# A change to a kernel

A Trainium2 kernel in Tile for eight cores. Each change is traced through the code before it is run; then its result is given, and at the end why.

## The inputs

From the reference program:

~~~python
kernel_name = 'mk_adaln_ffn_d1_seqx_r4_7fd389'
~~~

The reference program's inputs, by name, type and shape, before any split over the cores:

~~~text
x: bfloat16 [16, 256, 512]
cond_2048: bfloat16 [16, 512]
L0_cond_Wq: bfloat16 [256, 256]
L0_cond_Wk: bfloat16 [256, 256]
L0_cond_Wv: bfloat16 [256, 256]
L0_cond_b: bfloat16 [1]
L0_ffn_w_gate_up: bfloat16 [4096, 512]
L0_ffn_w_proj: bfloat16 [512, 2048]
~~~

## The kernel

This version passes the check below.

~~~python
import concourse.tile as tile
import concourse.bass as bass
from concourse import mybir
from concourse.masks import make_identity
BF = mybir.dt.bfloat16
F32 = mybir.dt.float32
I32 = mybir.dt.int32
U16 = mybir.dt.uint16
AF = mybir.ActivationFunctionType
ALU = mybir.AluOpType
AX = mybir.AxisListType
GROUP = [list(range(8))]
EPS = 1.1920928955078125e-07
SAFE = 300.0
def input_shard_spec():
    c = ("core_a", "core_b", "hbm")
    return {
        "x": (c, None, None),
        "cond_2048": (c, None),
        "L0_ffn_w_gate_up": (c, None),
        "L0_ffn_w_proj": (None, c),
    }
def kernel(tc, ins, outs):
    nc = tc.nc
    out = outs[0]
    x, cond = ins["x"], ins["cond_2048"]
    with tc.sbuf_pool(name="cs", bufs=1) as cs, \
         tc.sbuf_pool(name="wk", bufs=2) as wk, \
         tc.psum_pool(name="ps3", bufs=1) as ps3, \
         tc.psum_pool(name="ps1", bufs=2) as ps1, \
         tc.psum_pool(name="psV", bufs=1) as psV, \
         tc.psum_pool(name="psG", bufs=2) as psG, \
         tc.manual_schedule():
        wqkv = cs.tile([128, 3, 2, 256], BF, name="wqkv")
        xt = cs.tile([128, 4, 512], BF, name="xt")
        wg = cs.tile([128, 3072], BF, name="wg")
        mr = cs.tile([2, 512], BF, name="mr")
        xr = x[:, :, :].rearrange("b (k p) t -> p b k t", p=128)
        wsrc = ins["L0_ffn_w_gate_up"][:, :].rearrange("(a p) d -> p a d", p=128)
        wdst = wg[:, 0:2048].rearrange("p (a d) -> p a d", a=4)
        nc.scalar.dma_start(out=wqkv[:, 1, 0], in_=ins["L0_cond_Wk"][0:128, :])
        nc.scalar.dma_start(out=mr[:], in_=cond[:, :])
        nc.sync.dma_start(out=wqkv[:, 0, 0], in_=ins["L0_cond_Wq"][0:128, :])
        nc.sync.dma_start(out=xt[:, 0:2], in_=xr[:, 0])
        nc.sync.dma_start(out=wdst[:, 0:2], in_=wsrc[:, 0:2])
        for i, n in enumerate(("L0_cond_Wq", "L0_cond_Wk")):
            nc.sync.dma_start(out=wqkv[:, i, 1], in_=ins[n][128:256, :])
        nc.sync.dma_start(out=wqkv[:, 2], in_=ins["L0_cond_Wv"][:, :].rearrange("(a p) c -> p a c", p=128))
        nc.sync.dma_start(out=wdst[:, 2:4], in_=wsrc[:, 2:4])
        nc.sync.dma_start(out=xt[:, 2:4], in_=xr[:, 1])
        nc.sync.dma_start(out=wg[:, 2048:3072].rearrange("p (a d) -> p a d", a=4),
                          in_=ins["L0_ffn_w_proj"][:, :].rearrange("(a p) d -> p a d", p=128))
        warm = cs.tile([128, 512], BF, name="warm")
        nc.vector.memset(warm[:], 0.0)
        one = cs.tile([128, 1], F32, name="one")
        nc.vector.memset(one[:], 1.0)
        ones_bf = cs.tile([128, 1], BF, name="ones_bf")
        nc.vector.memset(ones_bf[:], 1.0)
        mhalf = cs.tile([128, 1], F32, name="mhalf")
        nc.vector.memset(mhalf[:], -0.5)
        tdum = cs.tile([128, 1], F32, name="tdum")
        nc.scalar.activation(tdum[:], one[:], AF.Exp)
        ident = cs.tile([128, 128], BF, name="ident")
        make_identity(nc, ident[:])
        pidx = cs.tile([128, 1], I32, name="pidx")
        nc.gpsimd.iota(pidx[:], pattern=[[0, 1]], base=0, channel_multiplier=1)
        jidx = cs.tile([128, 128], I32, name="jidx")
        nc.gpsimd.iota(jidx[:], pattern=[[1, 128]], base=0, channel_multiplier=0)
        ph = cs.tile([128, 1], I32, name="ph")
        nc.vector.tensor_scalar(ph[:], pidx[:], 4, None, op0=ALU.arith_shift_right)
        par = cs.tile([128, 1], I32, name="par")
        nc.vector.tensor_scalar(par[:], ph[:], 1, None, op0=ALU.bitwise_and)
        jh = cs.tile([128, 128], I32, name="jh")
        nc.vector.tensor_scalar(jh[:], jidx[:], 4, None, op0=ALU.arith_shift_right)
        phf = cs.tile([128, 1], F32, name="phf")
        nc.vector.tensor_copy(phf[:], ph[:])
        eo = cs.tile([128, 2], F32, name="eo")
        nc.vector.tensor_scalar(eo[:, 0:1], par[:], 0, None, op0=ALU.is_equal)
        nc.vector.tensor_scalar(eo[:, 1:2], par[:], 1, None, op0=ALU.is_equal)
        bdiag = cs.tile([128, 128], F32, name="bdiag")
        nc.vector.tensor_scalar(bdiag[:], jh[:], phf[:, 0:1], None, op0=ALU.is_equal)
        b64 = cs.tile([128, 128], BF, name="b64")
        nc.vector.memset(b64[:], 0.0)
        nc.vector.memset(b64[0:64, 0:64], 1.0)
        nc.vector.memset(b64[64:128, 64:128], 1.0)
        ones2 = cs.tile([2, 128], BF, name="ones2")
        nc.vector.memset(ones2[:], 1.0)
        wps = ps3.tile([128, 3, 512], F32, name="wps", tag="t3")
        for _ in range(7):
            nc.tensor.matmul(wps[:, 0], warm[:, 0:128], warm[:], start=True, stop=True)
        def warm_pe(n, pool, tag):
            d = pool.tile([128, 512], F32, name="warmps", tag=tag)
            for _ in range(n):
                nc.tensor.matmul(d[:], warm[:, 0:128], warm[:], start=True, stop=True)
        wT = cs.tile([128, 3, 2, 256], BF, name="wT")
        def wtrans(parts, pool, tag, copy):
            tp = pool.tile([128, len(parts), 2, 128], BF, name="tp", tag=tag)
            for n, (i, ob) in enumerate(parts):
                for cb in range(2):
                    nc.tensor.transpose(tp[:, n, cb], wqkv[:, i, ob, cb * 128:(cb + 1) * 128], ident[:])
            (i, ob), (j, ob2) = parts[0], parts[-1]
            if i == j:
                dst = wT[:, i].rearrange("p c (o f) -> p o c f", o=2)[:, ob:ob2 + 1]
            else:
                dst = wT[:, i:j + 1, :, ob * 128:(ob + 1) * 128]
            if copy is nc.scalar:
                nc.scalar.copy(dst, tp[:])
            else:
                copy.tensor_copy(dst, tp[:])
        mcol = cs.tile([128, 10], F32, name="mcol")
        eff = cs.tile([2, 512], BF, name="eff")
        gd = cs.tile([2, 2], BF, name="gd")
        def mask_a():
            a0 = cs.tile([2, 512], F32, name="a0")
            am = cs.tile([2, 1], F32, name="am")
            gv = cs.tile([2, 1], F32, name="gv")
            nc.vector.tensor_scalar(a0[:], mr[:], -1.0, 1.0, op0=ALU.mult, op1=ALU.add)
            nc.vector.tensor_reduce(out=am[:], in_=a0[:], op=ALU.min, axis=AX.X)
            nc.vector.tensor_scalar(eff[:], a0[:], am[:, 0:1], None, op0=ALU.is_equal)
            nc.vector.tensor_scalar(gv[:], am[:], 0.0, None, op0=ALU.is_equal)
            nc.vector.tensor_scalar(gd[:], ident[0:2, 0:2], gv[:, 0:1], None, op0=ALU.mult)
        def mask_b():
            mps = psV.tile([128, 10], F32, name="mps", tag="v")
            for kb in range(4):
                nc.tensor.matmul(mps[:, 2 * kb:2 * kb + 2], eff[:, kb * 128:(kb + 1) * 128], ident[0:2, 0:2],
                                 start=True, stop=True)
            nc.tensor.matmul(mps[:, 8:10], ones2[:], gd[:], start=True, stop=True)
            nc.scalar.copy(mcol[:], mps[:])
        qs, ks, vs, yT = {}, {}, {}, {}
        BV = dict(pool=psV, tag="v")
        BG = dict(pool=psG, tag="g")
        qst = {}
        def qk_mm(c, i, pool=psG, tag="g"):
            b, ob = divmod(c, 2)
            osl = slice(ob * 128, ob * 128 + 128)
            qp = pool.tile([128, 512], F32, name="qk"[i] + "p", tag=tag)
            for cb in range(2):
                nc.tensor.matmul(qp[:], wT[:, i, cb, osl], xt[:, 2 * b + cb], start=cb == 0, stop=cb == 1)
            return qp
        def gate(c, qm, km, dst, mid=None):
            qk = wk.tile([128, 1], F32, name="qk")
            nc.vector.tensor_mul(qk[:], qm[:], km)
            if mid:
                mid()
            bp = psV.tile([128, 1], F32, name="bp", tag="v")
            nc.tensor.matmul(bp[:], bdiag[:], qk[:], start=True, stop=True)
            nc.vector.scalar_tensor_tensor(dst[:], bp[:].broadcast_to([128, 2]), SAFE, eo[:],
                                           op0=ALU.is_le, op1=ALU.mult)
        def rmax(out, in_):
            nc.vector.tensor_reduce(out=out, in_=in_, op=ALU.max, axis=AX.X, apply_absolute_value=True)
        def gq(c):
            return mcol[:, 8 + c // 2:9 + c // 2]
        def q_part(c, bank):
            qp = qk_mm(c, 0, **bank)
            qs[c] = cs.tile([128, 512], BF, name=f"qt{c}")
            nc.vector.tensor_copy(qs[c][:], qp[:])
        kps = {}
        def k_mm(c, bank):
            kps[c] = qk_mm(c, 1, **bank)
        def k_evac(c):
            kp = kps[c]
            kr = wk.tile([128, 512], BF, name="kr")
            nc.vector.tensor_scalar(kr[:], kp[:], gq(c), None, op0=ALU.mult)
            qst.setdefault(c, {})["kr"] = kr
        def k_part(c, bank):
            k_mm(c, bank)
            k_evac(c)
        def q_max(c):
            qm = wk.tile([128, 1], F32, name="qm")
            rmax(qm[:], qs[c][:])
            qst.setdefault(c, {})["qm"] = qm
        def k_max(c):
            km = wk.tile([128, 1], F32, name="km")
            rmax(km[:], qst[c]["kr"][:])
            qst[c]["km"] = km
        def qkv_b(c, mid=None):
            kr, qm, km = (qst[c][n] for n in ("kr", "qm", "km"))
            g = wk.tile([128, 2], F32, name="g")
            gate(c, qm, km[:], g, mid)
            ke = cs.tile([128, 2, 512], BF, name=f"ke{c}")
            for p in range(2):
                nc.vector.tensor_scalar(ke[:, p], kr[:], g[:, p:p + 1], None, op0=ALU.mult)
            ks[c] = ke
        def qkv_first():
            qp = qk_mm(0, 0)
            kp = qk_mm(0, 1)
            mask_b()
            qt = cs.tile([128, 512], BF, name="qt0")
            kr = wk.tile([128, 512], BF, name="kr")
            qm = wk.tile([128, 1], F32, name="qm")
            km = wk.tile([128, 1], F32, name="km")
            rmax(qm[:], qp[:])
            rmax(km[:], kp[:])
            nc.scalar.copy(qt[:], qp[:])
            nc.scalar.activation(kr[:], kp[:], AF.Copy, scale=gq(0))
            qs[0], qst[0] = qt, dict(kr=kr, qm=qm, km=km)
        def vproj(b, h, pool=psG, tag="g"):
            if h == 0:
                va = cs.tile([128, 4, 16, 17], BF, name=f"va{b}")
                vs[b] = va
                nc.gpsimd.tensor_copy(va[:, :, :, 16],
                                      mcol[:, b:8:2].unsqueeze(2).broadcast_to([128, 4, 16]))
            va = vs[b]
            vp = pool.tile([128, 2, 16, 16], F32, name="vp", tag=tag)
            for j in range(2):
                tb = 2 * h + j
                for cb in range(2):
                    nc.tensor.matmul(vp[:, j].rearrange("p a d -> p (a d)"),
                                     xt[:, 2 * b + cb, tb * 128:(tb + 1) * 128], wT[:, 2, cb],
                                     start=cb == 0, stop=cb == 1)
            nc.vector.tensor_tensor(va[:, 2 * h:2 * h + 2, :, 0:16], vp[:],
                                    mcol[:, 4 * h + b:4 * h + b + 3:2].unsqueeze(2).unsqueeze(3)
                                    .broadcast_to([128, 2, 16, 16]), op=ALU.mult)
        sc, pt = {}, {}
        def scores(k):
            c, pr, kb = k // 8, (k % 8) // 4, k % 4
            t3 = ps3.tile([128, 3, 512], F32, name="t3")
            t1 = ps1.tile([128, 512], F32, name="t1")
            for i in range(4):
                r = 32 * i
                nc.tensor.matmul(t3[:, i] if i < 3 else t1[:], ks[c][r:r + 32, pr, kb * 128:(kb + 1) * 128],
                                 qs[c][r:r + 32], start=True, stop=True)
            sc[k] = (t3, t1)
        def exp_a(k):
            p = wk.tile([128, 4, 512], BF, name="p", bufs=9)
            nc.scalar.activation(p[:, 0:3], sc[k][0][:], AF.Exp, scale=0.25)
            pt[k] = p
        def exp_b(k):
            nc.scalar.activation(pt[k][:, 3], sc[k][1][:], AF.Exp, scale=0.25)
        pvt = {}
        def pv_head(c, pr, i):
            b, ob = divmod(c, 2)
            if i == 0:
                pvt[c, pr] = psV.tile([128, 4, 4, 17], F32, name="pv", tag="v")
            pv = pvt[c, pr]
            k0 = 8 * c + 4 * pr
            for qb in range(4):
                for kb in range(4):
                    nc.tensor.matmul(pv[:, qb, i], pt[k0 + kb][:, i, qb * 128:(qb + 1) * 128],
                                     vs[b][:, kb, 8 * ob + 2 * i + pr], start=kb == 0, stop=kb == 3)
            if i == 3:
                if pr == 0:
                    yT[c] = cs.tile([128, 4, 2, 64], BF, name=f"y{c}")
                y = yT[c]
                rc = wk.tile([128, 4, 4], F32, name="rc")
                nc.vector.reciprocal(rc[:], pv[:, :, :, 16])
                nc.vector.tensor_tensor(y[:, :, pr].rearrange("p q (h d) -> p q h d", d=16),
                                        pv[:, :, :, 0:16], rc[:].unsqueeze(3).broadcast_to([128, 4, 4, 16]),
                                        op=ALU.mult)
        WA = [cs.tile([128, 8, 1024], BF, name=f"WA{i}") for i in range(3)]
        wst = {}
        def w_load(i, evac, pool=psG, tag="g"):
            tp = pool.tile([128, 1024], BF, name="tpw", tag=tag)
            for j in range(8):
                if i < 2:
                    src = wg[:, (2 * i + j % 2) * 512 + (j // 2) * 128:][:, 0:128]
                else:
                    src = wg[:, 2048 + (j % 4) * 256 + (j // 4) * 128:][:, 0:128]
                nc.tensor.transpose(tp[:, j * 128:(j + 1) * 128], src, ident[:])
            raw = wk.tile([128, 1024], BF, name="wraw")
            ab = wk.tile([128, 1024], BF, name="wabs")
            wst[i] = [raw, ab]
            if evac == "act":
                nc.scalar.copy(raw[:], tp[:])
            else:
                nc.vector.tensor_copy(raw[:], tp[:])
                w_abs(i)
        def w_abs(i):
            raw, ab = wst[i]
            nc.vector.tensor_scalar(ab[:].bitcast(U16), raw[:].bitcast(U16), 0x7FFF, None, op0=ALU.bitwise_and)
        def w_scale(i, j, pool=psG, tag="g"):
            raw, ab = wst[i][0:2]
            if j == 0:
                wst[i].append(wk.tile([128, 1024], BF, name="whalf"))
            half = wst[i][2]
            sp = pool.tile([128, 512], F32, name="sp", tag=tag)
            nc.tensor.matmul(sp[:], b64[:], ab[:, j * 512:(j + 1) * 512], start=True, stop=True)
            nc.vector.tensor_scalar(half[:, j * 512:(j + 1) * 512], sp[:], 1.0 / 128.0, 0.5e-8,
                                    op0=ALU.mult, op1=ALU.max)
        def w_gt(i):
            raw, ab, half = wst[i]
            nc.vector.tensor_tensor(ab[:], ab[:], half[:], op=ALU.is_gt)
        def w_sign(i):
            raw, ab, half = wst[i]
            nc.vector.tensor_scalar(raw[:].bitcast(U16), raw[:].bitcast(U16), 0x8000, None, op0=ALU.bitwise_and)
            nc.vector.tensor_tensor(raw[:].bitcast(U16), raw[:].bitcast(U16), half[:].bitcast(U16),
                                    op=ALU.bitwise_or)
        def w_send(i, eng):
            raw, ab, half = wst[i]
            mine = cs.tile([128, 1024], BF, name=f"mine{i}")
            eng.tensor_tensor(mine[:], raw[:], ab[:], op=ALU.mult)
            with tc.collective(replica_groups=GROUP, shared_outs=[WA[i][:]], sems=1) as cc:
                inc = cc.remote_dma_broadcast_einops(WA[i][:], mine[:], remote_sem=cc.sems[0],
                                                     repeat="R p f -> S p R f")
                cc.wait_inc(cc.sems[0], inc, acquire=[WA[i][:]])
        hT, h2T, gut = {}, {}, {}
        HBS = ((0, 1, 4, 5), (8, 9, 12, 13), (2, 3, 6, 7), (10, 11, 14, 15))
        def gu_mm(hc, u, tail=False):
            c, pr = divmod(hc, 2)
            if pr == 0 and u == 0:
                hT[c] = wk.tile([128, 16, 128], BF, name="h")
                h2T[c] = wk.tile([128, 16, 128], BF, name="h2")
            if tail and u % 2:
                gt = ps1.tile([128, 512], F32, name="gu1", tag="t1")
            else:
                gt = psG.tile([128, 512], F32, name="gu", tag="g")
            gu = gt[:].rearrange("p (a f) -> p a f", a=8)
            ysl = yT[c][:, :, pr]
            for i in range(8):
                hb = HBS[u][i % 4]
                r = hb // 4 + (4 if i >= 4 else 0)
                wv = WA[(hb % 4) // 2][:, r].rearrange("p (k f) -> p k f", k=4)
                for kb in range(4):
                    nc.tensor.matmul(gu[:, i], wv[:, kb, (hb % 2) * 128:(hb % 2) * 128 + 128], ysl[:, kb],
                                     start=kb == 0, stop=kb == 3)
            gut[hc, u] = gu
        def gu_act(hc, u, last=False):
            c, pr = divmod(hc, 2)
            gu = gut[hc, u]
            th = wk.tile([128, 4, 64], BF, name="tanh", bufs=3)
            nc.scalar.activation(th[:], gu[:, 0:4], AF.Tanh)
            sl = wk.tile([128, 4, 64], BF, name="sl", bufs=3)
            nc.vector.scalar_tensor_tensor(sl[:], th[:], 1.0, gu[:, 0:4], op0=ALU.add, op1=ALU.mult)
            hd = hT[c][:, 4 * u:4 * u + 4].rearrange("p j (i e d) -> p j i e d", e=2, d=16)[:, :, :, pr]
            h2d = h2T[c][:, 4 * u:4 * u + 4].rearrange("p j (i e d) -> p j i e d", e=2, d=16)[:, :, :, pr]
            nc.vector.tensor_tensor(hd, sl[:].rearrange("p j (i d) -> p j i d", d=16),
                                    gu[:, 4:8].rearrange("p j (i d) -> p j i d", d=16), op=ALU.mult)
            (nc.vector if last else nc.gpsimd).tensor_tensor(h2d, hd, hd, op=ALU.mult)
        ppt, invt, sst = {}, {}, {}
        def sumsq(c, lo=0, hi=16, tail=False):
            if lo == 0:
                sst[c] = (ps1 if tail else psV).tile([128, 1], F32, name="ss", tag="t1" if tail else "v")
            ss = sst[c]
            for hb in range(lo, hi):
                nc.tensor.matmul(ss[:], h2T[c][:, hb], ones_bf[:], start=hb == 0, stop=hb == 15)
            if hi == 16:
                v = wk.tile([128, 1], F32, name="v")
                nc.vector.tensor_scalar(v[:], ss[:], 0.25 / 2048.0, EPS / 16.0, op0=ALU.mult, op1=ALU.add)
                inv = wk.tile([128, 1], F32, name="inv")
                nc.gpsimd.tensor_tensor(inv[:], v[:], mhalf[:], op=ALU.pow)
                invt[c] = inv
        def proj(c, lo, hi, d0, d1, pool=None, tag="v"):
            if lo == 0 and (c, d0) not in ppt:
                ppt[c, d0] = (pool or psV).tile([128, d1 - d0], F32, name="pp", tag=tag)[:]
            for j in range(lo, hi):
                hb = HBS[j // 4][j % 4]
                o = (hb % 2) * 512
                nc.tensor.matmul(ppt[c, d0], hT[c][:, j], WA[2][:, hb // 2, o + d0:o + d1],
                                 start=j == 0, stop=j == 15)
        ot = {}
        def scale_res(c, d0, d1):
            if c not in ot:
                ot[c] = cs.tile([128, 512], BF, name=f"o{c}")
            nc.vector.scalar_tensor_tensor(ot[c][:, d0:d1], ppt[c, d0], invt[c][:, 0:1], xt[:, c, d0:d1],
                                           op0=ALU.mult, op1=ALU.add)
        def projq(c, q):
            proj(c, 0, 16, q * 128, q * 128 + 128)
            scale_res(c, q * 128, q * 128 + 128)
        def send(c, d0=0, d1=512):
            b, ob = divmod(c, 2)
            every = cs.tile([128, 8, d1 - d0], BF, name=f"every{c}_{d0}")
            with tc.collective(replica_groups=GROUP, shared_outs=[every[:]], sems=1) as cc:
                inc = cc.remote_dma_broadcast_einops(every[:], ot[c][:, d0:d1], remote_sem=cc.sems[0],
                                                     repeat="R p f -> S p R f")
                cc.wait_inc(cc.sems[0], inc, acquire=[every[:]])
            dst = out[:, ob * 128:(ob + 1) * 128, d0:d1].rearrange("(r b) p t -> b p r t", b=2)
            nc.sync.dma_start(out=dst[b], in_=every[:])
        mask_a()
        wtrans([(0, 0)], psG, "g", nc.scalar)
        wtrans([(1, 0)], psG, "g", nc.scalar)
        for _ in range(2):
            nc.tensor.matmul(wps[:, 1], warm[:, 0:128], warm[:], start=True, stop=True)
        qkv_first()
        w_load(0, "act")
        qkv_b(0, lambda: wtrans([(0, 1), (1, 1)], ps1, "t1", nc.vector))
        wtrans([(2, 0), (2, 1)], ps1, "t1", nc.scalar)
        scores(0)
        w_abs(0)
        w_scale(0, 0)
        w_scale(0, 1)
        fill = {k: [] for k in range(64)}
        post = {k: [] for k in range(64)}
        def at(k, fn, *a, **kw):
            fill[k].append((fn, a, kw))
        at(1, warm_pe, 2, **BV)
        at(2, warm_pe, 2, **BV)
        at(4, warm_pe, 2, **BG)
        at(0, w_gt, 0)
        at(0, w_sign, 0)
        at(0, w_send, 0, nc.vector)
        at(0, vproj, 0, 0)
        at(0, vproj, 0, 1)
        at(1, w_load, 1, "dve")
        at(2, w_scale, 1, 0)
        at(2, w_scale, 1, 1)
        at(2, w_gt, 1)
        at(2, w_sign, 1)
        at(2, w_send, 1, nc.vector)
        at(3, q_part, 1, BG)
        at(3, k_mm, 1, BG)
        at(4, k_evac, 1)
        at(4, q_max, 1)
        at(4, k_max, 1)
        at(6, w_load, 2, "dve", **BV)
        at(7, w_scale, 2, 0, **BV)
        at(9, w_scale, 2, 1, **BV)
        at(9, w_gt, 2)
        at(10, k_part, 2, BV)
        at(10, w_sign, 2)
        at(10, w_send, 2, nc.vector)
        at(11, vproj, 1, 0, **BV)
        at(11, q_max, 2)
        at(12, k_max, 2)
        at(13, vproj, 1, 1, **BV)
        at(15, q_part, 3, BV)
        at(16, q_max, 3)
        at(19, k_part, 3, BV)
        at(19, k_max, 3)
        for c in range(2):
            at(8 * c + 14, sumsq, c)
        at(30, sumsq, 2)
        bg = {k: fill[k] for k in fill}
        fill = {k: [] for k in range(64)}
        for hc in range(8):
            c, pr = divmod(hc, 2)
            at(4 * hc + 4, pv_head, c, pr, 2)
            at(4 * hc + 4, pv_head, c, pr, 3)
        for k in range(40):
            fill[k].extend(bg[k])
        late = []
        for hc in range(8):
            for u in range(4):
                k = 4 * hc + 5 + u
                if k < 32:
                    at(k, gu_mm, hc, u)
                    post[k + 1].append((hc, u))
                else:
                    late.append((hc, u))
        for c, k in ((1, 5), (2, 12), (3, 20)):
            at(k, qkv_b, c)
        at(9, q_part, 2, BV)
        for c in range(3):
            for q, k in enumerate((14, 17, 18, 21)):
                if 8 * c + k < 32:
                    at(8 * c + k, projq, c, q)
            if c < 2:
                at(8 * c + 21, send, c)
        for hc in range(8):
            c, pr = divmod(hc, 2)
            at(4 * hc + 3, pv_head, c, pr, 0)
            at(4 * hc + 3, pv_head, c, pr, 1)
        for k in range(32):
            exp_a(k)
            for cu in post[k]:
                gu_act(*cu)
            exp_b(k)
            if k < 31:
                scores(k + 1)
            for fn, a, kw in fill[k]:
                fn(*a, **kw)
        for cu in post[32]:
            gu_act(*cu)
        for fn, a, kw in fill[32]:
            fn(*a, **kw)
        for q in range(1, 4):
            pool, tag = ((psG, "g"), (ps1, "t1"), (psV, "v"))[q - 1]
            proj(2, 0, 16, q * 128, q * 128 + 128, pool, tag)
            scale_res(2, q * 128, q * 128 + 128)
        send(2)
        prev = None
        for j, (hc, u) in enumerate(late):
            gu_mm(hc, u, tail=True)
            if prev:
                gu_act(*prev)
            prev = (hc, u)
        gu_act(*prev, last=True)
        proj(3, 0, 12, 0, 256)
        sumsq(3, 0, 12, tail=True)
        sumsq(3, 12, 16, tail=True)
        proj(3, 12, 16, 0, 256)
        scale_res(3, 0, 256)
        send(3, 0, 256)
        proj(3, 0, 16, 256, 512, pool=psG, tag="g")
        scale_res(3, 256, 512)
        send(3, 256, 512)
~~~

## The check

Each version is built for the chip and then run in the instruction-level simulator with its race detector on. The run must end, and the outputs must be finite and agree with the reference within bounds. A version can fail by a data race, a semaphore race, a deadlock, NaN or inf, wrong values, a read of memory that it has not written, or a refusal by the build. The simulator fills memory that was never written with NaN and refuses most reads of bytes that still belong to an earlier tile. Tile gives a tile its slot at its first write; tiles of one tag take their slots in the order in which the code first writes them, while other ready work may be reordered; a deadlock over slots is found when the kernel is built.

## Change 1, to the kernel above

~~~diff
--- before.py
+++ after.py
@@ -85,6 +85,8 @@
         nc.vector.memset(b64[64:128, 64:128], 1.0)
         ones2 = cs.tile([2, 128], BF, name="ones2")
         nc.vector.memset(ones2[:], 1.0)
+        idf2 = cs.tile([2, 2], F32, name="idf2")
+        nc.vector.tensor_copy(idf2[:], ident[0:2, 0:2])
         wps = ps3.tile([128, 3, 512], F32, name="wps", tag="t3")
         for _ in range(7):
             nc.tensor.matmul(wps[:, 0], warm[:, 0:128], warm[:], start=True, stop=True)
@@ -129,7 +131,7 @@
         qs, ks, vs, yT = {}, {}, {}, {}
         BV = dict(pool=psV, tag="v")
         BG = dict(pool=psG, tag="g")
-        qst = {}
+        qst, gs, unsafe = {}, {}, {}
         def qk_mm(c, i, pool=psG, tag="g"):
             b, ob = divmod(c, 2)
             osl = slice(ob * 128, ob * 128 + 128)
@@ -175,7 +177,8 @@
             qst[c]["km"] = km
         def qkv_b(c, mid=None):
             kr, qm, km = (qst[c][n] for n in ("kr", "qm", "km"))
-            g = wk.tile([128, 2], F32, name="g")
+            g = cs.tile([128, 2], F32, name=f"g{c}")
+            gs[c] = g
             gate(c, qm, km[:], g, mid)
             ke = cs.tile([128, 2, 512], BF, name=f"ke{c}")
             for p in range(2):
@@ -194,6 +197,12 @@
             nc.scalar.copy(qt[:], qp[:])
             nc.scalar.activation(kr[:], kp[:], AF.Copy, scale=gq(0))
             qs[0], qst[0] = qt, dict(kr=kr, qm=qm, km=km)
+        def flag(c):
+            n = psV.tile([1, 1], F32, name="nsafe", tag="v")
+            for j in range(4):
+                nc.tensor.matmul(n[:], gs[c + j // 2][:, j % 2:j % 2 + 1], one[:], start=j == 0, stop=j == 3)
+            unsafe[c] = cs.tile([1, 1], I32, name=f"unsafe{c}")
+            nc.vector.tensor_scalar(unsafe[c][:], n[:], 255.5, None, op0=ALU.is_lt)
         def vproj(b, h, pool=psG, tag="g"):
             if h == 0:
                 va = cs.tile([128, 4, 16, 17], BF, name=f"va{b}")
@@ -247,6 +256,43 @@
                 nc.vector.tensor_tensor(y[:, :, pr].rearrange("p q (h d) -> p q h d", d=16),
                                         pv[:, :, :, 0:16], rc[:].unsqueeze(3).broadcast_to([128, 4, 4, 16]),
                                         op=ALU.mult)
+        def exact_attention(c):
+            b, ob = divmod(c, 2)
+            kp = qk_mm(c, 1, **BV)
+            mx = wk.tile([128, 4, 512], BF, name="mx", tag="p", bufs=9)
+            kx, qh, px, pxt = (mx[:, n] for n in range(4))
+            nc.vector.tensor_scalar(kx, kp[:], gq(c), None, op0=ALU.mult)
+            bias = wk.tile([2, 512], BF, name="bias", bufs=1)
+            nc.vector.tensor_scalar(bias[:], eff[:], -1.0, 1e30, op0=ALU.add, op1=ALU.mult)
+            sel = wk.tile([2, 128], BF, name="sel", bufs=1)
+            nc.vector.tensor_scalar(sel[:], ones2[:], idf2[:, b:b + 1], None, op0=ALU.mult)
+            for h in range(8):
+                i, pr = divmod(h, 2)
+                nc.vector.tensor_scalar(qh, qs[c][:], bdiag[:, 16 * h:16 * h + 1], None, op0=ALU.mult)
+                for qb in range(4):
+                    sp = psV.tile([128, 512], F32, name="sx", tag="v")
+                    nc.tensor.matmul(sp[:], qh[:, qb * 128:(qb + 1) * 128], kx, start=True, stop=False)
+                    nc.tensor.matmul(sp[:], sel[:], bias[:], start=False, stop=True)
+                    nm = wk.tile([128, 1], F32, name="nm", bufs=1)
+                    nc.vector.tensor_reduce(out=nm[:], in_=sp[:], op=ALU.max, axis=AX.X)
+                    nc.vector.tensor_scalar(nm[:], nm[:], -0.25, None, op0=ALU.mult)
+                    nc.scalar.activation(px, sp[:], AF.Exp, bias=nm[:, 0:1], scale=0.25)
+                    tp = psV.tile([128, 4, 128], BF, name="pxt", tag="v")
+                    for kb in range(4):
+                        nc.tensor.transpose(tp[:, kb], px[:, kb * 128:(kb + 1) * 128], ident[:])
+                    nc.vector.tensor_copy(pxt, tp[:].rearrange("p k q -> p (k q)"))
+                    pv = psV.tile([128, 17], F32, name="pvx", tag="v")
+                    for kb in range(4):
+                        nc.tensor.matmul(pv[:], pxt[:, kb * 128:(kb + 1) * 128], vs[b][:, kb, 8 * ob + h], start=kb == 0, stop=kb == 3)
+                    rc = wk.tile([128, 1], F32, name="rcx", bufs=1)
+                    nc.vector.reciprocal(rc[:], pv[:, 16:17])
+                    nc.vector.tensor_scalar(yT[c][:, qb, pr, 16 * i:16 * i + 16], pv[:, 0:16], rc[:, 0:1], None,
+                                            op0=ALU.mult)
+        def exact_ffn(c, parts):
+            for pr in parts:
+                for u in range(4):
+                    gu_mm(2 * c + pr, u, bank=BV)
+                    gu_act(2 * c + pr, u)
         WA = [cs.tile([128, 8, 1024], BF, name=f"WA{i}") for i in range(3)]
         wst = {}
         def w_load(i, evac, pool=psG, tag="g"):
@@ -295,12 +341,14 @@
                 cc.wait_inc(cc.sems[0], inc, acquire=[WA[i][:]])
         hT, h2T, gut = {}, {}, {}
         HBS = ((0, 1, 4, 5), (8, 9, 12, 13), (2, 3, 6, 7), (10, 11, 14, 15))
-        def gu_mm(hc, u, tail=False):
+        def gu_mm(hc, u, tail=False, bank=None):
             c, pr = divmod(hc, 2)
-            if pr == 0 and u == 0:
+            if pr == 0 and u == 0 and c not in hT:
                 hT[c] = wk.tile([128, 16, 128], BF, name="h")
                 h2T[c] = wk.tile([128, 16, 128], BF, name="h2")
-            if tail and u % 2:
+            if bank:
+                gt = bank["pool"].tile([128, 512], F32, name="gux", tag=bank["tag"])
+            elif tail and u % 2:
                 gt = ps1.tile([128, 512], F32, name="gu1", tag="t1")
             else:
                 gt = psG.tile([128, 512], F32, name="gu", tag="g")
@@ -438,13 +486,37 @@
                     late.append((hc, u))
         for c, k in ((1, 5), (2, 12), (3, 20)):
             at(k, qkv_b, c)
+            if c != 2:
+                at(k + 1, flag, c - 1)
         at(9, q_part, 2, BV)
         for c in range(3):
             for q, k in enumerate((14, 17, 18, 21)):
                 if 8 * c + k < 32:
                     at(8 * c + k, projq, c, q)
-            if c < 2:
-                at(8 * c + 21, send, c)
+        def exact01():
+            with tc.If(nc.values_load(unsafe[0][0:1, 0:1], min_val=0, max_val=1) == 1):
+                for c in range(2):
+                    for d in (hT, h2T):
+                        hx = wk.tile([128, 4, 512], BF, name="hx", tag="p", bufs=9)
+                        d[c] = hx[:].rearrange("p a (b t) -> p (a b) t", b=4)
+                    exact_attention(c)
+                    exact_ffn(c, (0, 1))
+                    sumsq(c)
+                    for q in range(4):
+                        del ppt[c, 128 * q]
+                        projq(c, q)
+            send(0)
+            send(1)
+        def exact23():
+            with tc.If(nc.values_load(unsafe[2][0:1, 0:1], min_val=0, max_val=1) == 1):
+                exact_attention(2)
+                exact_ffn(2, (0, 1))
+                sumsq(2)
+                del ppt[2, 0]
+                projq(2, 0)
+                exact_attention(3)
+                exact_ffn(3, (0,))
+        at(29, exact01)
         for hc in range(8):
             c, pr = divmod(hc, 2)
             at(4 * hc + 3, pv_head, c, pr, 0)
@@ -462,6 +534,7 @@
             gu_act(*cu)
         for fn, a, kw in fill[32]:
             fn(*a, **kw)
+        exact23()
         for q in range(1, 4):
             pool, tag = ((psG, "g"), (ps1, "t1"), (psV, "v"))[q - 1]
             proj(2, 0, 16, q * 128, q * 128 + 128, pool, tag)
~~~

### Trace

1. The diff in order.
 - `idf2`: a [2,2] F32 copy of an `ident` corner.
 - `gs`, `unsafe`: new dicts. `g` moves from the rotating pool to `cs`, one tile per c.
 - `flag(c)`: a psV "v" tile [1,1], four matmuls, and an I32 flag.
 - `exact_attention`, `exact_ffn`: use psV "v", tag "p" tiles, and new `bias`, `sel`, `nm`, `rcx`.
 - `gu_mm`: gains `bank`, and allocates `h`/`h2` only when c is not in `hT`.
 - Schedule: `flag` at 6 and 21. `send(0)` and `send(1)` move into `exact01` at 29. `exact23` runs after fill[32]. Both hold a `tc.If`.

2. Flag arithmetic. `at(k + 1, flag, c - 1)` gives flag(0) at 6 and flag(2) at 21. `qkv_b(1)` runs at 5 and `qkv_b(3)` at 20, so gs[0..1] and gs[2..3] are written first. Each g has one of its two columns at 1 per safe partition, because `eo` splits on parity. The sum over two c is 256 when all are safe. `n < 255.5` then yields 0, otherwise 1. The operands are F32 in SBUF with a PSUM output, one group with start at j=0 and stop at j=3. The flag is written before both loads.

3. Is psV with one slot overcommitted? `pv` lives from fill[4hc+3] to the head of fill[4hc+4]. In fill[3] its calls are appended last, and in fill[4] the closing heads come first. flag at 6 and at 21 lies outside both windows. For exact01 at 29, hc=6 closes at 28 and hc=7 opens at 31. exact23 follows fill[32], where hc=7 closes. Inside the blocks the order is `sx`, `pxt`, `pvx`; `sx` is last read by the exp before `pxt` is written, `pxt` is copied out before `pvx`, and `pvx` is read before the next `sx`. No cycle forms.

4. Does tag "p" run short? At k=29 the unconsumed p tiles are 28 and 29. exact01 adds two hx and one mx per c, six in all. That makes 8 of 9. After it, k=30 and 31 take one free slot and slots released by the block. exact23 takes two mx tiles when every p is spent. This closes by count.

5. Space, added since the pool is nearly full. The `cs` tiles of the old code come to 136794 bytes per partition: WA 49152, every* 32768, ke 8192, wg 6144, mine 6144, va 4352, xt, qt, y and o at 4096 each, wqkv and wT at 3072 each, and the rest smaller. `wk` comes to 70840: p 36864, h and h2 16384, the w tiles 12288, tanh and sl 3072, kr 2048, and small ones. The sum is 207634. The Trainium skill's SBUF page leaves about 208 KiB, 212992 bytes. The additions are `bias` 1024, `sel` 256, and some tiny tiles, about 1350 before rounding. Roughly 4 KB remains for rounding of about thirty tiny tiles. It fits.

6. Operands of the exact path. `qh` is `qs[c]` masked by the per-partition F32 column `bdiag[:, 16h]`, which is 1 on head h's 16 rows. `sx` takes qh against kx with start, then `sel` [2,128] against `bias` [2,512] with stop: one group, one bank. VectorE and ScalarE read PSUM with one PSUM input each. The transposes write four 128-column BF blocks, an even unit-step run. `pvx` is [128,17]. `yT[c]` already exists for c=0..3. All are legal.

7. Rebinding in exact01. The block sets `hT[0..1]` and `h2T[0..1]` to hx views and replaces `ppt[c,128q]` and `invt[c]`. Who uses those names after the block? The last such reads are projq(1,3), `8*1+21 = 29`, queued in fill[29] before `at(29, exact01)`. After the block, `send(0)` and `send(1)` read only `ot[c]`, and `if c not in ot` keeps the old tile. With the branch untaken, `ot` holds the ordinary result. This one closes on the `ot` guard.

8. Rebinding in exact23, name by name. `hT[2]`, `hT[3]` are kept by `c not in hT`. `gut[4..6,u]` are rebound; later `gu_act` calls come from `late`, which begins with (6,3), and each gut is rebound again by `gu_mm(hc, u, tail=True)`. `ppt[2,0]` is deleted and recreated; later `proj` calls use d0 = 128, 256, 384. `ot[2]` is kept. `sst[2]` is not read later.

9. What about `invt[2]`? In the block, `sumsq(2)` runs with hi=16 and executes
 `inv = wk.tile([128, 1], F32, name="inv")`, `nc.gpsimd.tensor_tensor(inv[:], v[:], mhalf[:], op=ALU.pow)`, `invt[c] = inv`.
 The Python assignment happens at build time whichever way the branch goes. The sole write of this tile is an instruction inside `tc.If(... == 1)`. Directly after exact23 comes
 `for q in range(1, 4): ... scale_res(2, q * 128, q * 128 + 128)`,
 outside the If, and `scale_res` reads `invt[c][:, 0:1]` with c=2. The good value from `at(30, sumsq, 2)` sits in the earlier tile, which no name reaches any more.

10. Is the branch untaken in the check? `gate` compares the per-head sum of qm·km with SAFE = 300, and unsafe heads get zeroed keys, so both g columns would drop those heads. The earlier version passed with no fallback, which points to a safe input and flag 0. The input draw is not printed, so this is an inference. With flag 0 the write is skipped and the three `scale_res` reads meet bytes that this tile never received.

11. Which bytes are those? Tag `inv` has two slots. First writes in code order are c0, c1, exact0, exact1, c2, exact2, c3. With alternating slots exact2 takes the slot of c1/exact1; with any other assignment it still takes a slot an earlier `inv` filled. So the read lands on bytes that belong to an earlier tile, which the simulator refuses. The dependency tracking sees a write in code order, so nothing stops it at build time.

12. Would anything mask it? `v` has the same shape but is consumed inside the block. Chunk 3 runs its own `sumsq(3)` in the open, so it is sound. Chunks 0 and 1 are sound by step 7.

13. Weighing. psV, tag p, space and operands close. The read of `invt[2]` after an untaken exact23 is certain on every schedule when the flag is 0, and comes before the final sends. The forecast is a refused read of another tile's bytes; were it let through, the values of three quarters of chunk 2 would use the wrong scale.

Verdict before the run: it reads memory that it has not written, or goes out of bounds (chance of passing: 6 in 100).

### Result

The version read memory that it had not written, or went out of bounds.

~~~text
concourse.bass_interp.WorkerFailure: Worker process crashed during simulation: 1 (exit code 1), 2 (exit code 1), 3 (exit code 1), 4 (exit code 1), 5 (exit code 1), 6 (exit code 1), 7 (exit code 1), 8 (exit code 1)
Worker 1 raised RuntimeError: Attempt to read data for sbuf tensor inv_5831 (id: 456) accessed memory that's potentially conflicting with
- inv_1790 (line 387, id: 156)
(The other workers' errors are in this exception's `raised`, and on stderr.)
~~~

## Trying a fix

Steps 9 to 11 found this fault: inv_5831 is the tile that the skipped `sumsq(2)` binds to `invt[2]`, and inv_1790 is likely chunk 1's tile, the earlier holder of those bytes. The exact path must overwrite the existing `invt[2]`, so that either branch leaves a valid scale.

~~~diff
--- before.py
+++ after.py
@@ -385,7 +385,7 @@
                 v = wk.tile([128, 1], F32, name="v")
                 nc.vector.tensor_scalar(v[:], ss[:], 0.25 / 2048.0, EPS / 16.0, op0=ALU.mult, op1=ALU.add)
-                inv = wk.tile([128, 1], F32, name="inv")
-                nc.gpsimd.tensor_tensor(inv[:], v[:], mhalf[:], op=ALU.pow)
-                invt[c] = inv
+                if c not in invt:
+                    invt[c] = wk.tile([128, 1], F32, name="inv")
+                nc.gpsimd.tensor_tensor(invt[c][:], v[:], mhalf[:], op=ALU.pow)
         def proj(c, lo, hi, d0, d1, pool=None, tag="v"):
             if lo == 0 and (c, d0) not in ppt:
~~~

`sumsq(2)` at 30 writes the one tile that `invt[2]` names, and the branch only overwrites it, so `scale_res` reads written bytes either way. Four `inv` tiles now share two slots: chunk 2 follows chunk 0 after `exact01` at 29, and chunk 3 follows chunk 1, so no cycle forms. `hT`, `h2T` and `ot` keep their tiles where needed after `exact23`. The remaining risk is a later fault hidden by the stopped run, which looks small. Chance of passing: 88 in 100.

The patched version passed the check.

The pass confirms that the read after the join meets written bytes when the arm is skipped, and that the four `inv` tiles still get their slots without a deadlock. It does not show the value that a taken arm leaves in `invt[2]`; nor was the patched version run on a chip. The patch cures the fault and gives up no part of the change. The printed code shows no other place that needs the same mend.

## Why change 1 failed

The rule comes from the check: most reads of bytes that still belong to an earlier tile are refused, and this one was. A tile whose sole write sits in a skipped arm owns no bytes that a reader after the join may use. Before the change `sumsq(2)` ran once, outside any If, so each read of `invt[2]` followed its write.

By the code, a chip would be harmed when the arm is skipped: with the slots taken in turn, columns 128 to 511 of chunk 2 would be scaled by another chunk's factor.

The trace in hindsight. The forecast was right. Step 9 decided it, and step 11 named the refusal that came.

The counts in steps 2, 4 and 8 recompute: 256 safe entries, 8 of 9 "p" tiles, and `late` beginning at (6,3).

Step 10 rested on an inference, since the input draw is not printed. The refused read fits an untaken arm, so the result supports it. Both versions were built, which settles the space and slot doubts of steps 3 to 5. The pass of the patched version shows no second fault behind the first on the path that ran. The values of the taken arms, walked in steps 6 to 8, are not shown by either run.

To carry over. When a helper that stores a fresh tile in a dict is called again inside a `tc.If` arm, list each name it rebinds and find the readers after the join. Each must still name a tile that is written when the arm is skipped.
